# A change to a kernel

A Trainium2 kernel in Tile. Each change is traced through the code before it is run; then its result is given, and at the end why.

## The inputs

From the reference program:

~~~python
kernel_name = 'mk_flamingo_gated_d2_seqx_r2_5f9576'
~~~

The reference program's inputs, by name, type and shape:

~~~text
x: float32 [8, 100, 512]
ctx_1024: float32 [8, 722, 512]
mask_BxS2_ik0: int32 [8, 722]
g_xattn: float32 [2]
g_ffn: float32 [2]
L0_xattn_Wq: float32 [512, 512]
L0_xattn_bq: float32 [512]
L0_xattn_Wk: float32 [512, 512]
L0_xattn_bk: float32 [512]
L0_xattn_Wv: float32 [512, 512]
L0_xattn_bv: float32 [512]
L0_ffn_w1_w: float32 [2048, 512]
L0_ffn_w1_s: float32 [2048]
L0_ffn_w2_w: float32 [2048, 512]
L0_ffn_w2_s: float32 [2048]
L0_ffn_h1_w: float32 [2048, 2048]
L0_ffn_h1_s: float32 [2048]
L0_ffn_h2_w: float32 [2048, 2048]
L0_ffn_h2_s: float32 [2048]
L0_ffn_w3_w: float32 [512, 2048]
L0_ffn_w3_s: float32 [512]
L1_xattn_Wq: float32 [512, 512]
L1_xattn_bq: float32 [512]
L1_xattn_Wk: float32 [512, 512]
L1_xattn_bk: float32 [512]
L1_xattn_Wv: float32 [512, 512]
L1_xattn_bv: float32 [512]
L1_xattn_Wo: float32 [512, 512]
L1_xattn_bo: float32 [512]
L1_ffn_w_gate: float32 [2048, 512]
L1_ffn_w_up: float32 [2048, 512]
L1_ffn_w_down: float32 [512, 2048]
~~~

## The kernel

This version passes the check below. Parts that the changes do not touch are left out, as marked.

~~~python
import math
from contextlib import ExitStack
import concourse.bass as bass
import concourse.tile as tile
from concourse import mybir
from concourse._compat import with_exitstack
from concourse.masks import make_identity
F32 = mybir.dt.float32
F32R = mybir.dt.float32r
BF16 = mybir.dt.bfloat16
FP8 = mybir.dt.float8e4
I32 = mybir.dt.int32
U16 = mybir.dt.uint16
AF = mybir.ActivationFunctionType
ALU = mybir.AluOpType
AX = mybir.AxisListType
PSUM = bass.MemoryType.PSUM
ET = mybir.EngineType
ORDERED = {ET.PE, ET.DVE, ET.Activation, ET.Pool, ET.SP}
B, S, D = 8, 100, 512
SK = 722
H, W = 16, 32
T = B * S
P = 128
KC = D // P
HID = 2048
HC = HID // P
HALF = SK // 2
NK = 6
PARTS = ([(0, 384), (384, 338)], [(0, 362), (362, 360)])
SPLIT_PARTS = [(0, 242), (242, 240), (482, 240)]
KEYS = (
# ... lines 33 to 35 left out
TH, BH = T // 2, B // 2
EPS = 1e-5
MASK_C = 10000.0
MAGIC = 12582912.0
LOWEST = -3.0e38
HIGH = 1.0 - 2.0**-13
LEAP = 4096.0
BY_TANH = range(B - 3)
MM = 1.0 / 600
def flow(tc: tile.TileContext, a: dict, out: bass.AP, verdict):
    nc = tc.nc
    short = verdict is not None
    top = ExitStack()
    top.enter_context(tc.manual_schedule(engines=ORDERED))
    def pool(es, name, bufs=1, side="left", **kw):
        name = name if short else name + "_all"
        return es.enter_context(
            tc.tile_pool(name=name, bufs=bufs, side=side, reuse_waits="tile", **kw)
        )
    const = pool(top, "const")
    small = pool(top, "small", 4)
    rows = pool(top, "rows", 2)
    kv_even = pool(top, "kv_even")
    wts = pool(top, "wts")
    xts = pool(top, "xts")
    ps_sc = pool(top, "ps_sc", 4, space=PSUM)
    ps_p = pool(top, "ps_p", 2, space=PSUM)
    ps_t = pool(top, "ps_t", 2, space=PSUM)
    rooms = {}
    def load(name, shape, tag, home=const, src=None):
        t = home.tile(shape, F32, tag=tag, name=tag)
        nc.sync.dma_start(t, a[name] if src is None else src)
        return t
    def room(shape, name, dtype=F32):
        return wts.tile(shape, dtype, tag="w", name=name, bufs=3)
    def more_room(shape, name, dtype=F32):
        return rooms["more"].tile(shape, dtype, tag="w", name=name)
    def half_room(shape, name, dtype=F32):
        return wts.tile(shape, dtype, tag="half", name=name, bufs=2)
    def weights(src, shape, name):
        t = room(shape, name)
        nc.sync.dma_start(t, src)
        return t
    def in_halves(src, name):
        chunks = []
        for h in range(2):
            t = half_room([P, KC // 2, D], name)
            nc.sync.dma_start(t, src[:, h * KC // 2 : (h + 1) * KC // 2, :])
            chunks += [t[:, c, :] for c in range(KC // 2)]
        return chunks
    def four(tag, dtype=F32):
        return [xts.tile([P, TH], dtype, tag=f"{tag}{c}", name=f"{tag}{c}") for c in range(KC)]
    state = {"fill": iter(()), "owed": 0.0, "pace": 1.0, "spare": iter(())}
    def take(us):
        state["owed"] += us * state["pace"]
        while state["owed"] > 0:
            spent = next(state["fill"], None)
            if spent is None:
                state["owed"] = 0.0
                return
            state["owed"] -= spent
    def refill(made, pace=1.0):
        state["fill"] = made
        state["pace"] = pace
        state["owed"] = 0.0
    mv = const.tile([S, B, 2], F32, tag="mv", name="mv")
    def ln_stats(b):
        st = small.tile([S, 6], F32, tag="st", name="st")
        nc.vector.bn_stats(st, x[:, b, :])
        nc.vector.bn_aggr(mv[:, b, :], st)
    def ln_root(b0, b1, by_scalar=False):
        n = b1 - b0
        v = small.tile([S, n], F32, tag="ln_v", name="ln_v")
        nc.vector.tensor_scalar_add(v, mv[:, b0:b1, 1], EPS)
        r = small.tile([S, n], F32, tag="ln_r", name="ln_r")
        if by_scalar:
            nc.scalar.activation(r, v, AF.Sqrt)
            nc.vector.reciprocal(r, r)
        else:
            nc.gpsimd.tensor_tensor(r, v, root[:, :n], ALU.pow)
        return v, r
    def ln_rstd(v, r):
        n = v.shape[1]
        u = small.tile([S, n], F32, tag="ln_u", name="ln_u")
        nc.vector.tensor_mul(u, r, r)
        nc.vector.tensor_mul(u, u, v)
        nc.vector.tensor_scalar(u, u, -0.5, 1.5, ALU.mult, ALU.add)
        rstd = small.tile([S, n], F32, tag="ln_rstd", name="ln_rstd")
        nc.vector.tensor_mul(rstd, r, u)
        return rstd
    def ln_apply(dst, b, rstd):
        nc.vector.tensor_scalar(dst, x[:, b, :], mv[:, b, 0:1], rstd, ALU.subtract, ALU.mult)
    def ln_turned(h, by_scalar):
        rstd = ln_rstd(*ln_root(h * BH, (h + 1) * BH, by_scalar))
        def normal(i):
            xn = rows.tile([S, D], F32, tag="row", name="xn")
            ln_apply(xn, h * BH + i, rstd[:, i : i + 1])
            return xn
        xn = normal(0)
        yield None, None
        for i in range(BH):
            pt = ps_t.tile([P, KC, S], F32, tag="pst", name="ps_xn")
# ... lines 138 to 143 left out
    def load_ctx(i, part, beside=None):
        k0, kn = PARTS[i // B][part]
        t = rooms["ctx"].tile([P, KC, PARTS[0][0][1]], F32, tag="ctxT", name=f"ctxT{i}_{part}")
        if beside is None:
            nc.sync.dma_start(t[:, :, :kn], a["ctxT"][i % B][:, :, k0 : k0 + kn])
        else:
            for c in range(KC):
                nc.sync.dma_start(beside[0][:, c, :], beside[1][:, c, :])
                nc.sync.dma_start(t[:, c, :kn], a["ctxT"][i % B][:, c, k0 : k0 + kn])
        ctx_tiles[i, part] = t
    def split_ctx(i, part, idle=False):
        k0, kn = SPLIT_PARTS[part]
        sets = [
            rooms["ctx"].tile([P, KC, SPLIT_PARTS[0][1]], F32R, tag=t, name=t, bufs=2)
# ... lines 158 to 160 left out
        for half in range(2):
            cs = slice(half * KC // 2, (half + 1) * KC // 2)
            raw = rooms["ctx"].tile([P, KC // 2, SPLIT_PARTS[0][1]], F32, tag="ctx_raw", name="ctx_raw")
# ... lines 164 to 175 left out
        ctx_tiles[i, part] = sets
    def split_weights(src, rooms3, name, by_vector=True):
        raws = []
        for half in range(2):
            raw = half_room([P, KC // 2, D], name)
            nc.sync.dma_start(raw, src[:, half * KC // 2 : (half + 1) * KC // 2, :])
            raws.append(raw)
        sets = []
        yield sets
        halves = [slice(half * KC // 2, (half + 1) * KC // 2) for half in range(2)]
        sets += [home([P, KC, D], f"{name}_{t}", F32R) for home, t in zip(rooms3, "gm")]
        g, m = sets
        for cs, raw in zip(halves, raws):
# ... lines 189 to 217 left out
    def projections(i, wk, wv, bk, more):
        home = rooms["kv_odd"] if i % 2 else kv_even
        layer = i // B
        kT = home.tile([P, KC, SK], F32, tag="kT", name=f"kT{i}")
        v = [home.tile([P, NK, D // 2], F32, tag=f"v{h}", name=f"v{h}_{i}") for h in range(2)]
        if more and not layer:
            load_ctx(i + 1, 0)
        def make_split():
            for part, (k0, kn) in enumerate(SPLIT_PARTS):
# ... lines 227 to 231 left out
                for oc in range(KC):
                    ps = ps_p.tile([P, 512], F32, tag="ps", name="ps_k")
# ... lines 234 to 243 left out
                for half in range(2):
                    cols = slice(half * 256, (half + 1) * 256)
                    for kc, (r0, rn) in enumerate(KEYS[1]):
                        if not k0 <= r0 < k0 + kn:
                            continue
                        ps = ps_p.tile([P, 512], F32, tag="ps", name="ps_v")
# ... lines 250 to 257 left out
        def make():
            for part, (k0, kn) in enumerate(PARTS[layer]):
# ... lines 260 to 266 left out
                for oc, c in order:
                    if c == 0:
                        sums[oc] = home.tile([P, 512], F32, tag=tag, name="ps_k")
# ... lines 270 to 285 left out
                for kc, (r0, rn) in enumerate(KEYS[layer]):
                    if not k0 <= r0 < k0 + kn:
                        continue
                    ps = ps_p.tile([P, 512], F32, tag="ps", name="ps_v")
# ... lines 290 to 304 left out
    def queries(h, wq, bq, xT, dst, by_scalar=False):
# ... lines 306 to 313 left out
        for oc in range(KC):
            ps = ps_t.tile([P, 512], F32, tag="pst", name="ps_q")
# ... lines 316 to 327 left out
    def turned_room():
        return [
            rooms["pT"].tile([P, TH], F32, tag="pT", name="xT", bufs=6) for _ in range(KC)
        ]
    def attention(layer, kv, follow, qT, bias_of, between, beyond, wo, bv, bo, pick):
        gate = tg[:S, layer : layer + 1]
        def scores(b, oc, h, kT, bias, ps, m2):
            cols = slice(h * HALF, (h + 1) * HALF)
            q0 = b % BH * S
            sc = []
            for j in range(4):
                rs = slice(j * W, (j + 1) * W)
                t = ps_sc.tile([P, 512], F32, tag="sc", name="sc")
                nc.tensor.matmul(
                    t[:S, :HALF],
                    qT[b // BH][oc][rs, q0 : q0 + S],
                    kT[rs, oc, cols],
                    start=True,
                    stop=True,
                )
                sc.append(t)
            for j in range(4):
                nc.vector.tensor_tensor_reduce(
                    ps[j][:, cols],
                    sc[j][:S, :HALF],
                    bias[:, cols],
                    1.0,
                    LOWEST,
                    ALU.add,
                    ALU.max,
                    m2[:, j, h : h + 1],
                )
        def exponents(oc, ps, m2, sums):
            negm = small.tile([S, 4], F32, tag="negm", name="negm")
            nc.vector.reduce_max(negm, m2, axis=AX.X, negate=True)
            yield
            for j in range(4):
# ... lines 365 to 372 left out
        def turn(ps, c, vector):
            k0, kn = KEYS[layer][c]
            bank = ps_t.tile([P, 512], F32, tag="pst", name="ps_pT")
            pt = bank[:, : 4 * S].rearrange("p (j s) -> p j s", j=4)
            for j in range(4):
                nc.tensor.transpose(pt[:kn, j, :], ps[j][:, k0 : k0 + kn], ident[:S, :S])
            sb = rooms["pT"].tile([P, 4, S], F32, tag="pT", name="pT", bufs=6)
            if vector and c % 2:
                nc.vector.tensor_copy(sb[:kn], pt[:kn])
            else:
                nc.scalar.copy(sb[:kn], pt[:kn])
            return sb, bank[:, 4 * S : 5 * S]
        def values(oc, v, pT, o, oT):
            for c, (k0, kn) in enumerate(KEYS[layer]):
                for j in range(4):
                    cols = slice((4 * oc % 8 + j) * W, (4 * oc % 8 + j + 1) * W)
                    nc.tensor.matmul(
                        o[j * W : (j + 1) * W, :],
                        v[oc // 2][:kn, c, cols],
                        pT[c][:kn, j, :],
                        start=(c == 0),
                        stop=(c == NK - 1),
                    )
            nc.vector.tensor_copy(oT[:, oc, :], o)
        def finish(b, oT, sums):
            rinv = small.tile([S, H], F32, tag="rinv", name="rinv")
            nc.vector.reciprocal(rinv, sums)
            yield
            if wo is None:
                pt = ps_t.tile([P, 512], F32, tag="pst", name="ps_ob")
# ... lines 403 to 405 left out
                t = rows.tile([S, D], F32, tag="row", name="t")
# ... lines 407 to 409 left out
                    rinv.unsqueeze(2).to_broadcast([S, H, W]),
                    ALU.mult,
                )
                nc.vector.tensor_add(t, t, bv)
            else:
                pr = ps_t.tile([P, 512], F32, tag="pst", name="ps_rT")
                nc.tensor.transpose(pr[:H, :S], rinv, ident[:S, :S])
                yield
                rT = small.tile([H, S], F32, tag="rT", name="rT")
                nc.vector.tensor_copy(rT, pr[:H, :S])
                yield
                pt = ps_t.tile([P, KC, S], F32, tag="pst", name="ps_r")
                for c in range(KC):
                    nc.tensor.matmul(pt[:, c, :], pick[c // 2][:, c % 2, :, :], rT, start=True, stop=True)
                yield
                nc.vector.tensor_mul(oT, oT, pt)
                yield
                ps = ps_t.tile([P, 512], F32, tag="pst", name="ps_wo")
                for c in range(KC):
                    nc.tensor.matmul(
                        ps[:S, :], oT[:, c, :], wo[c], start=(c == 0), stop=(c == KC - 1)
                    )
                yield
                t = rows.tile([S, D], F32, tag="row", name="t")
                nc.vector.tensor_add(t, ps[:S, :], bo)
            yield
            nc.vector.scalar_tensor_tensor(x[:, b, :], t, gate, x[:, b, :], ALU.mult, ALU.add)
            ln_stats(b)
        held = None
        exps = ending = iter(())
        def settle():
            b0, oc0, v0, ps0, oT0, sums0 = held
            vector = layer == 0 or b0 < B - 1
            dealt = (0, 4) if vector else (0, 2, 4)
            got = []
            for c in range(NK):
                got.append(turn(ps0, c, vector))
                take(0.74)
                if c in dealt:
                    next(exps, None)
                next(state["spare"], None)
            values(oc0, v0, [g[0] for g in got], got[NK - 2][1], oT0)
            if oc0 < KC - 1:
                return iter(())
            end = finish(b0, oT0, sums0)
            next(end)
            return end
        nxt = kv
        for b in range(B):
            for _ in state["fill"]:
                pass
            kT, v = nxt[:2]
            nxt = follow(b)
            refill(nxt[2], 0.88 if layer and b < B - 1 else 1.0)
            bias = bias_of(b)
            sums = small.tile([S, H], F32, tag="sums", name="sums")
            if layer:
                oT = xts.tile([P, KC, S], F32, tag=f"xc{2 + b % 2}", name="oT")
            else:
                oT = rooms["oT"].tile([P, KC, S], F32, tag="oT", name="oT")
            for oc in range(KC):
                ps = [rooms["p"].tile([S, SK], F32, tag="p", name="p") for _ in range(4)]
                m2 = small.tile([S, 4, 2], F32, tag="m2", name="m2")
                scores(b, oc, 0, kT, bias, ps, m2)
                for i in range(5):
                    next(exps, None)
                    take(0.66)
                    if i:
                        next(ending, None)
                for _ in exps:
                    pass
                scores(b, oc, 1, kT, bias, ps, m2)
                exps = exponents(oc, ps, m2, sums)
                for _ in range(3):
                    take(0.73)
                    next(ending, None)
                for _ in ending:
                    pass
                next(exps)
                between(b, oc)
                if held is not None:
                    ending = settle()
                held = (b, oc, v, ps, oT, sums)
                beyond(b, oc)
        def last():
            for _ in exps:
                yield
            take(1.5)
            for _ in settle():
                yield
        return last()
    WT = F32R if short else F32
    COST = TH / 2400 * (1 if short else 4) + 0.016
    def block(src, shape, name):
        w = room(shape, name, WT)
        nc.gpsimd.dma_start(w, src)
        return w
    def split(two, cols, src):
        if short:
            nc.scalar.copy(two[0][:, cols], src)
            nc.vector.tensor_sub(two[1][:, cols], src, two[0][:, cols].bitcast(F32))
        else:
            nc.scalar.copy(two[0][:, cols], src)
    HI_LO = (("xa", "xc"), ("xb", "xa")) if short else (("xa",), ("xb",))
    def normalised(h, tags, by_scalar=False):
        xs = list(zip(*[four(t, WT) for t in tags]))
        for cols, pt in ln_turned(h, by_scalar):
            if pt is not None:
                for c in range(KC):
                    split(xs[c], cols, pt[:, c, :])
            yield xs
    def product(acc, w, ins):
        for c, two in enumerate(ins):
            for k, part in enumerate(two):
                nc.tensor.matmul(
                    acc[:, :TH],
                    w[:, c, :],
                    part,
                    start=(c == 0 and k == 0),
                    stop=(c == len(ins) - 1 and k == len(two) - 1),
                )
                if (c, k) < (len(ins) - 1, len(two) - 1):
                    yield COST
    def feed_forward(hf, xs, sets, work, hooks):
        everything = slice(0, TH)
        def parts(home, oc):
            tags = ("hi", "lo") if short else ("hi",)
            return [
                home(oc).tile([P, TH], WT, tag=f"{t}{oc}", name=f"{t}{oc}") for t in tags
            ]
        h = []
        for op in range(HC // 2):
            w = block(a["w12"][op], [P, 2, 2, KC, P], "w12")
            next(work[0], None)
            for j in range(2):
                oc = 2 * op + j
                acc = []
                for m in range(2):
                    acc.append(ps_sc.tile([P, 512], F32, tag="sc", name="ps_h"))
                    yield from product(acc[m], w[:, m, j, :, :], xs)
                    if m == 0:
                        g = homes[1, 0].tile([P, TH], F32, tag="g", name="g", bufs=2)
                        nc.scalar.activation(
                            g, acc[0][:, :TH], AF.Silu, scale=scales["w1_s"][:, oc : oc + 1]
                        )
                        yield COST
# ... lines 556 to 559 left out
                split(two, everything, g)
                h.append(two)
                yield COST
        for layer, m in enumerate(("h1", "h2")):
            outs = []
            for oc in range(HC):
                w = block(a[m + "_w"][oc], [P, HC, P], m)
                acc = ps_sc.tile([P, 512], F32, tag="sc", name="ps_h")
                yield from product(acc, w, h)
                g = homes[1, 0].tile([P, TH], F32, tag="g", name="g", bufs=2)
                nc.scalar.activation(
# ... lines 571 to 573 left out
                split(two, everything, g)
                outs.append(two)
                next(work[1 + layer], None)
                yield COST
            h = outs
            for _ in work[1 + layer]:
                pass
        hooks[0]()
        yT = four("xc")
        acc = [ps_sc.tile([P, 512], F32, tag="sc", name="ps_w3") for _ in range(KC)]
        for q in range(HC // KC):
            w = block(a["w3_w"][q], [P, KC, D], "w3")
            if q == HC // KC - 1:
                hooks[1]()
            for oc in range(KC):
                cols = slice(oc * P, (oc + 1) * P)
                for c in range(KC):
                    for k, part in enumerate(h[q * KC + c]):
# ... lines 592 to 596 left out
                        yield COST
                if q == HC // KC - 1:
                    nc.scalar.activation(
                        yT[oc], acc[oc][:, :TH], AF.Identity, scale=s3g[:, oc : oc + 1]
                    )
        hooks[2]()
        for i in range(BH):
            pt = ps_t.tile([P, 512], F32, tag="pst", name="ps_y")
# ... lines 605 to 613 left out
    def inspections():
        blocks = [a["w12"][i].rearrange("p a b c d -> p (a b c d)") for i in range(HC // 2)]
        blocks += [a[m][i].rearrange("p a b -> p (a b)") for m in ("h1_w", "h2_w") for i in range(HC)]
        blocks += [a["w3_w"][i].rearrange("p a b -> p (a b)") for i in range(HC // KC)]
        n = HID // 2
        blocks = [src[:, h * n : (h + 1) * n] for src in blocks for h in range(2)]
        home = rooms["seen"]
        seen = home.tile([P, n], I32, tag="seen", name="seen")
        part = home.tile([P, n], I32, tag="part", name="part")
        nc.gpsimd.memset(seen, 0)
        def fetch(src):
            w = home.tile([P, n], F32, tag="w_seen", name="w_seen", bufs=2)
            nc.gpsimd.dma_start(w, src)
            return w
# ... lines 628 to 636 left out
        worst = small.tile([P, 1], F32, tag="worst", name="worst")
        nc.vector.reduce_max(worst, seen, axis=AX.X)
        yield
        pt = ps_t.tile([P, 512], F32, tag="pst", name="ps_seen")
        nc.tensor.transpose(pt[:1, :P], worst, ident)
        most = small.tile([1, 1], F32, tag="most", name="most")
# ... lines 643 to 646 left out
    NAMES = ("w_gate", "w_up", "w_down")
    def mean_weights():
        for name in NAMES:
            sums = small.tile([P, 8], F32, tag="w_sums", name="w_sums")
            for i in range(8):
                w = half_room([P, HID // 2], name)
                cols = slice(i % 2 * HID // 2, (i % 2 + 1) * HID // 2)
                nc.sync.dma_start(w, a[name][i // 2][:, cols])
                yield
                nc.scalar.activation(w, w, AF.Abs, accum_out=sums[:, i : i + 1])
            yield
            row = small.tile([P, 1], F32, tag="w_row", name="w_row")
            nc.vector.reduce_sum(row, sums, axis=AX.X)
            yield
            tot = ps_t.tile([P, 512], F32, tag="pst", name="ps_mean")
            nc.tensor.matmul(tot[:, 0:1], ones, row, start=True, stop=True)
            mean = const.tile([P, 1], F32, tag=name + "_m", name=name + "_m")
            nc.vector.tensor_scalar(mean, tot[:, 0:1], 1.0 / (D * HID), 1e-5, ALU.mult, ALU.max)
            inv = const.tile([P, 1], F32, tag=name + "_i", name=name + "_i")
            nc.vector.reciprocal(inv, mean)
            quant[name] = mean, inv
        mg, mu, md = (quant[name][0] for name in NAMES)
        k = [const.tile([P, 1], F32, tag=f"q_k{i}", name=f"q_k{i}") for i in range(5)]
# ... lines 670 to 675 left out
    dram = top.enter_context(
        tc.tile_pool(name="dram" if short else "dram_all", bufs=1, space=bass.MemoryType.DRAM)
    )
    def quantise_weights():
        pieces = [(name, i) for name in NAMES for i in range(8)]
        for name in NAMES:
            quant[name] += (dram.tile([P, 4, HID], FP8, tag=name, name=name + "_dram"),)
        def fetch(name, i):
            w = half_room([P, HID // 2], name)
            cols = slice(i % 2 * HID // 2, (i % 2 + 1) * HID // 2)
            nc.sync.dma_start(w, a[name][i // 2][:, cols])
            return w, cols
        ahead = fetch(*pieces[0])
        yield
        for k, (name, i) in enumerate(pieces):
# ... lines 691 to 695 left out
            t = rows.tile([P, HID // 2], FP8, tag="row", name="w_small")
            nc.vector.tensor_scalar(t, w, 1.0, None, ALU.min, saturate=False)
            nc.sync.dma_start(quant[name][2][:, i // 2, cols], t)
            yield
    def fetch_quantised():
        for name in NAMES:
            t = more_room([P, 4, HID], name + "_q", FP8)
            nc.sync.dma_start(t, quant[name][2])
            quant[name] = quant[name][:2] + (t,)
    factors = const.tile([S, B, 3], F32, tag="factors", name="factors")
    turned_rows, roots = {}, {}
    def token_roots(b0, b1):
        v, r = ln_root(b0, b1)
        for b in range(b0, b1):
            roots[b] = v[:, b - b0 : b - b0 + 1], r[:, b - b0 : b - b0 + 1]
    def quantised_token_rows(b):
        k = quant["k"]
        rstd = ln_rstd(*roots[b])
        yield
        xn = rows.tile([S, D], F32, tag="row", name="xn4")
        ln_apply(xn, b, rstd)
        yield
        am = small.tile([S, 1], F32, tag="q_am", name="q_am")
        nc.vector.reduce_max(am, xn, axis=AX.X, apply_absolute_value=True)
        nc.vector.tensor_scalar_max(am, am, 1e-5)
        yield
        s = small.tile([S, 1], F32, tag="q_s", name="q_s")
        nc.vector.reciprocal(s, am)
        nc.vector.tensor_scalar_mul(s, s, 127.0)
        nc.vector.tensor_scalar(xn, xn, s, MAGIC, ALU.mult, ALU.add)
        yield
        xq = rows.tile([S, D], BF16, tag="xq", name="xq", bufs=1)
        nc.vector.tensor_scalar(xq, xn, MAGIC, 127.0, ALU.subtract, ALU.min)
        yield
        f = factors[:, b, :]
        if b in BY_TANH:
            nc.vector.tensor_mul(f[:, 0:1], am, k[0][:S])
            nc.vector.tensor_scalar(f[:, 1:2], am, am, k[1][:S], ALU.mult, ALU.mult)
        else:
            nc.vector.tensor_mul(f[:, 0:1], am, k[3][:S])
            nc.vector.tensor_mul(f[:, 1:2], am, k[4][:S])
        nc.vector.tensor_scalar_mul(f[:, 2:3], f[:, 1:2], 127.0)
        turned_rows[b] = xq
    def turn_token_rows(b):
        xq = turned_rows[b]
        pt = ps_t.tile([P, 8, S], BF16, tag="pst", name="ps_xq")
        for c in range(KC):
            nc.tensor.transpose(pt[:, c, :], xq[:, c * P : (c + 1) * P], ident_bf[:S, :S])
        if b % 2 == 0:
            turned_rows["pair"] = xts.tile([P, 2, KC, S], BF16, tag=f"xb{b // 2}", name="xqT")
        turned_rows[b] = turned_rows["pair"][:, b % 2]
        nc.scalar.copy(turned_rows[b], pt[:, :KC, :])
    def hidden_rows(b):
        xqT = turned_rows[b]
        h = room([S, HID], "hid")
        m4 = small.tile([S, 4], F32, tag="q_m4", name="q_m4")
        for oc in range(HID // 512):
            cols = slice(oc * 512, (oc + 1) * 512)
            acc = []
            for name, home, tag in (("w_gate", ps_sc, "sc"), ("w_up", ps_p, "ps")):
                ps = home.tile([P, 512], F32, tag=tag, name="ps_gu")
                acc.append(ps)
                for c in range(KC):
                    nc.tensor.matmul(
                        ps[:S, :],
                        xqT[:, c, :],
                        quant[name][2][:, c, cols],
                        start=(c == 0),
                        stop=(c == KC - 1),
                    )
                    if c < KC - 1:
                        yield STEP
                if len(acc) == 1:
                    g = rows.tile([S, 512], F32, tag="row", name="g4")
                    func = AF.Tanh if b in BY_TANH else AF.Silu
                    nc.scalar.activation(g, ps[:S, :], func, scale=factors[:, b, 0:1])
                    yield STEP
            if b in BY_TANH:
                nc.vector.scalar_tensor_tensor(g, g, 1.0, acc[0][:S, :], ALU.add, ALU.mult)
            nc.vector.tensor_mul(h[:, cols], g, acc[1][:S, :])
            nc.vector.reduce_max(
                m4[:, oc : oc + 1], h[:, cols], axis=AX.X, apply_absolute_value=True
            )
            yield STEP
        return h, m4
    STEP = D / 2400 + 0.002
    def quantised_hidden(b, h, m4):
        am = small.tile([S, 1], F32, tag="q_am", name="q_am")
        nc.vector.reduce_max(am, m4, axis=AX.X)
        nc.vector.tensor_scalar(am, am, factors[:, b, 1:2], 1e-5, ALU.mult, ALU.max)
        s = small.tile([S, 1], F32, tag="q_s", name="q_s")
        nc.vector.reciprocal(s, am)
        nc.vector.tensor_mul(s, s, factors[:, b, 2:3])
        fd = small.tile([S, 1], F32, tag="fd", name="fd")
        nc.vector.tensor_mul(fd, am, quant["k"][2][:S])
        hq = rooms["q2"].tile([S, HID], BF16, tag="hq", name="hq", bufs=2)
        engine = nc.gpsimd if b < B - 2 else nc.vector
        engine.tensor_scalar(h, h, s, MAGIC, ALU.mult, ALU.add)
        engine.tensor_scalar(hq, h, -MAGIC, 1.0, ALU.add, ALU.mult)
        return hq, fd
    def down_rows(b, hq, fd):
        hqT = rooms["q2"].tile([P, HC, S], BF16, tag="hqT", name="hqT", bufs=2)
        for q in range(2):
            pt = ps_t.tile([P, 8, S], BF16, tag="pst", name="ps_hq")
            for c in range(8):
                k = q * 8 + c
                nc.tensor.transpose(pt[:, c, :], hq[:, k * P : (k + 1) * P], ident_bf[:S, :S])
            nc.scalar.copy(hqT[:, q * 8 : (q + 1) * 8, :], pt)
            yield 0.5
        ps = ps_p.tile([P, 512], F32, tag="ps", name="ps_down")
        for c in range(HC):
            nc.tensor.matmul(
                ps[:S, :],
                hqT[:, c, :],
                quant["w_down"][2][:, c // KC, (c % KC) * D : (c % KC + 1) * D],
                start=(c == 0),
                stop=(c == HC - 1),
            )
            if c < HC - 1:
                yield STEP
        y = rows.tile([S, D], F32, tag="row", name="y4")
        nc.vector.scalar_tensor_tensor(y, ps[:S, :], fd, x[:, b, :], ALU.mult, ALU.add)
        nc.sync.dma_start(out[b], y)
        yield STEP
    def ffn_quantised():
        held = None
        for b in range(B - 1):
            h, m4 = yield from hidden_rows(b)
            now = quantised_hidden(b, h, m4)
            if held is not None:
                yield from down_rows(b - 1, *held)
            held = now
        yield from down_rows(B - 2, *held)
    left, right = ExitStack(), ExitStack()
    if short:
        rooms["seen"] = pool(left, "seen")
    masks = pool(left, "masks", 2)
    rooms["ctx"] = pool(left, "ctx0", 3)
    rooms["kv_odd"] = pool(right, "kv_odd0", side="right")
    rooms["p"] = pool(right, "p0", 8, side="right")
    rooms["pT"] = pool(right, "pT0", side="right")
    rooms["oT"] = pool(right, "oT0", 2, side="right")
    bk = load("L0_bk", [P, KC], "bk0")
    wk = room([P, KC, D], "wk0")
    load_ctx(0, 0, (wk, a["L0_Wk"]))
    wv = weights(a["L0_Wv"], [P, KC, D], "wv0")
    x = const.tile([S, B, D], F32, tag="x", name="x")
# ... lines 843 to 846 left out
    bq = load("L0_bq", [P, KC], "bq0")
    bv = load(None, [S, D], "brow", const, a["L0_bv"].partition_broadcast(S))
    gates = const.tile([P, 4], F32, tag="gates", name="gates")
    nc.sync.dma_start(gates[:, 0:2], a["g_xattn"].partition_broadcast(P))
    nc.sync.dma_start(gates[:, 2:4], a["g_ffn"].partition_broadcast(P))
    ident = const.tile([P, P], F32, tag="ident", name="ident")
    make_identity(nc, ident)
    ident_bf = const.tile([P, P], BF16, tag="ident_bf", name="ident_bf")
    nc.vector.tensor_copy(ident_bf, ident)
    ones = const.tile([P, P], F32, tag="ones", name="ones")
    nc.vector.memset(ones, 1.0)
    zero = const.tile([S, 1], F32, tag="zero", name="zero")
    nc.vector.memset(zero, 0.0)
    root = const.tile([S, BH], F32, tag="root", name="root")
    nc.vector.memset(root, -0.5)
    tg = const.tile([P, 4], F32, tag="tg", name="tg")
    def mask_bias(b):
        mf = masks.tile([S, SK], F32, tag="mask", name="mask")
# ... lines 865 to 872 left out
        mm = small.tile([S, 1], F32, tag="mask_m", name="mask_m")
# ... lines 874 to 877 left out
    biases = {}
    kv = projections(0, wk, wv, bk, True)
    refill(kv[2])
    qT = [four("xa"), four("xb")]
    for b in range(BH):
        ln_stats(b)
    made = queries(0, wq, bq, turned_room(), qT[0])
    next(made)
    take(19.5)
    for i, _ in enumerate(made):
        take(1.1)
        if i >= BH:
            ln_stats(i)
    made = queries(1, wq, bq, turned_room(), qT[1])
    next(made)
    take(2.2)
    for _ in made:
        take(1.1)
    nc.scalar.activation(tg, gates, AF.Tanh)
    for _ in mask_bias(0):
        pass
    wk1 = weights(a["L1_Wk"], [P, KC, D], "wk1")
    bk1 = load("L1_bk", [P, KC], "bk1")
    later = {}
    def follow0(b):
        if b + 1 < B:
            return projections(b + 1, wk, wv, bk, True)
        later["kv"] = projections(B, wk1, later["wv"], bk1, False)
        return later["kv"]
    entering = iter(())
    def between0(b, oc):
        nonlocal entering
        for _ in range(4 if 4 * (b * KC + oc) < 2 * (HC // 2 + 2 * HC + HC // KC) else 0):
            next(inspected, None)
        if (b, oc) in ((B - 1, KC - 3), (B - 1, KC - 2)):
            next(inspected, None)
        if oc == 1 and b + 1 < B:
            state["spare"] = mask_bias(b + 1)
            next(state["spare"])
        if oc == 2:
            for _ in state["spare"]:
                pass
        if (b, oc) == (B - 2, KC - 1):
            later["wv"] = weights(a["L1_Wv"], [P, KC, D], "wv1")
            entering = normalised(0, HI_LO[0])
    def beyond0(b, oc):
        if (b, oc) >= (B - 2, KC - 1):
            later["xs"] = next(entering)
    ending = attention(0, kv, follow0, qT, lambda b: biases[b], between0, beyond0, None, bv, None, None)
    for _ in inspected:
        pass
    for _ in state["fill"]:
        pass
    left.close()
    scales = {k: load(k, [P, HC], k) for k in ("w1_s", "w2_s", "h1_s", "h2_s")}
    s3g = load(None, [P, KC], "s3", const, a["w3_s"].rearrange("o (c p) -> p (o c)", p=P))
    nc.vector.tensor_scalar_mul(s3g, s3g, tg[:, 2:3])
    homes = {(1, 0): pool(left, "hidden1a")}
    def home_1(oc):
        return homes[1, 2 * oc // HC]
    def home_2(oc):
        return homes[2, 0]
    def nothing(*_):
        pass
    def second_tokens():
        for later["xs"] in normalised(1, HI_LO[1], True):
            yield
    means, quantising = mean_weights(), quantise_weights()
    def beside_first():
        for _ in range(HC // 4):
            for n in range(2):
                for _ in range(1 + n):
                    next(means)
                yield
    def beside_hidden():
        for i in range(HC):
            for _ in range(2 if i % 4 == 3 else 1):
                next(means, None)
            yield
    def beside_second():
        tokens = second_tokens()
        for i in range(HC):
            if i % 3 == 0:
                next(tokens, None)
            next(quantising)
            yield
        for _ in tokens:
            pass
# ... lines 966 to 974 left out
    for _ in ending:
# ... lines 976 to 979 left out
    for _ in state["fill"]:
        pass
    second = {}
    def second_queries():
        wq = in_halves(a["L1_Wq"], "wq1")
        bq = load("L1_bq", [P, KC], "bq1")
        second["bq"] = bq
        second["qT"] = [four("xb")]
        made = queries(0, wq, bq, four("xc"), second["qT"][0], True)
        next(made)
        yield
        yield
        yield from made
    def keys_ahead():
        second["wk"] = split_weights(a["L1_Wk"], [more_room] * 3, "wk1")
        next(second["wk"])
        yield
    def make_room():
        left.close()
        rooms["more"] = pool(left, "more", 3)
        rooms["ctx"] = pool(ctx1, "ctx1")
        for sets in second["wk"]:
            second["wk"] = sets
        split_ctx(B + 1, 0, True)
        second["wv"] = split_weights(a["L1_Wv"], [room] * 3, "wv1", False)
        next(second["wv"])
    def make_values():
        next(second["wv"])
    def make_more_room():
        right.close()
        rooms["kv_odd"] = pool(right, "kv_odd1", side="right")
        rooms["p"] = pool(right, "p1", 8, side="right")
        rooms["pT"] = pool(right, "pT1", side="right")
    def end_values():
        for sets in second["wv"]:
            second["wv"] = sets
    def after(*parts):
        for part in parts:
            yield from part
    ctx1 = ExitStack()
    refill(
        feed_forward(
            1,
            later["xs"],
            (home_2, home_1, home_2),
            (quantising, after(quantising, second_queries()), keys_ahead()),
            [make_room, make_values, make_more_room, end_values],
        )
    )
    for _ in state["fill"]:
        pass
    second["wq"] = in_halves(a["L1_Wq"], "wq1")
    wo = []
    bo = load(None, [S, D], "brow", const, a["L1_bo"].partition_broadcast(S))
    pick = []
    def output_bias():
        for g in range(2):
            t = xts.tile([H, 2, 4, W], F32, tag=f"xc{g}", name="pick")
# ... lines 1038 to 1043 left out
            )
            pick.append(t)
        bv = rows.tile([S, D], F32, tag="row", name="bv1")
        nc.sync.dma_start(bv, a["L1_bv"].partition_broadcast(S))
        wo.extend(in_halves(a["L1_Wo"], "wo1"))
        yield
        pt = ps_t.tile([P, KC, S], F32, tag="pst", name="ps_bvT")
        for c in range(KC):
            nc.tensor.transpose(pt[:, c, :], bv[:, c * P : (c + 1) * P], ident[:S, :S])
        bvr = rooms["pT"].tile([P, KC, S], F32, tag="pT", name="bvr", bufs=6)
        nc.vector.tensor_copy(bvr, pt)
        take(0.7)
        ps = ps_t.tile([P, 512], F32, tag="pst", name="ps_bv")
        for c in range(KC):
            nc.tensor.matmul(
                ps[:S, :], bvr[:, c, :], wo[c], start=(c == 0), stop=(c == KC - 1)
            )
        nc.vector.tensor_add(bo, ps[:S, :], bo)
        yield
    def follow1(b):
        if b + 1 < B:
            return projections(B + b + 1, second["wk"], second["wv"], bk1, b + 2 < B)
        ctx1.close()
        rooms["q2"] = pool(left, "q2")
        return None, None, ffn_quantised()
    outputs = output_bias()
    def between1(b, oc):
        if (b, oc) == (0, 0):
            second["qT"].append(four("xa"))
            for _ in queries(1, second["wq"], second["bq"], turned_room(), second["qT"][1], True):
                take(0.7)
        if b == 0 and oc < 2:
            next(outputs)
        if (b, oc) == (B - 2, KC - 1):
            fetch_quantised()
        if (b, oc) in rooting:
            token_roots(*rooting[b, oc])
        for _ in state["spare"]:
            pass
        if (b, oc) in turning:
            turn_token_rows(turning[b, oc] - 1)
        if (b, oc) in rounding:
            state["spare"] = quantised_token_rows(rounding[b, oc])
    rooting = {(3, 3): (0, 3), (4, 1): (3, 4), (5, 1): (4, 5), (6, 1): (5, 6), (7, 1): (6, 7)}
    rounding = {(4, 0): 0, (4, 2): 1, (5, 0): 2, (5, 2): 3, (6, 0): 4, (6, 2): 5, (7, 2): 6}
    turning = {(4, 2): 1, (5, 0): 2, (5, 2): 3, (6, 0): 4, (6, 2): 5, (7, 0): 6, (7, 3): 7}
    ending = attention(
        1,
        later["kv"],
        follow1,
        second["qT"],
        lambda b: zero.to_broadcast([S, SK]),
        between1,
        nothing,
        wo,
        None,
        bo,
        pick,
    )
    for _ in ending:
        take(1.1)
    token_roots(B - 1, B)
    for _ in quantised_token_rows(B - 1):
        take(0.8)
    turn_token_rows(B - 1)
    take(1.2)
    made = hidden_rows(B - 1)
    while True:
        try:
            next(made)
            take(0.1)
        except StopIteration as end:
            h, m4 = end.value
            break
    hq, fd = quantised_hidden(B - 1, h, m4)
    for _ in state["fill"]:
        pass
    for _ in down_rows(B - 1, hq, fd):
        pass
    for es in (left, right, top):
        es.close()
@with_exitstack
def flamingo_gated(ctx: ExitStack, tc: tile.TileContext, a: dict, out: bass.AP):
    nc = tc.nc
    keep = ctx.enter_context(tc.tile_pool(name="verdict", bufs=1))
    verdict = keep.tile([1, 1], I32, tag="verdict", name="verdict")
    flow(tc, a, out, verdict)
    general = nc.values_load(verdict[0:1, 0:1], min_val=0, max_val=1)
    with tc.If(general == 1):
        flow(tc, a, out, None)
def _layout(i):
    import numpy as np
    def square(w):
        return w.T.reshape(KC, P, D).transpose(1, 0, 2)
    def column(v):
        return v.reshape(-1, P).T
    def row(v):
        return v.reshape(1, -1)
    def paired(w):
        return w.reshape(HC // 2, 2, P, KC, P).transpose(0, 4, 1, 3, 2)
    def hidden(w):
        return w.reshape(HC, P, HC, P).transpose(0, 3, 2, 1)
    def back(w):
        return w.T.reshape(HC // KC, KC, P, D).transpose(0, 2, 1, 3)
    r = {
        "x": i["x"].transpose(1, 0, 2),
        "ctxT": i["ctx_1024"].transpose(0, 2, 1).reshape(B, KC, P, SK).transpose(0, 2, 1, 3),
        "mask": i["mask_BxS2_ik0"],
        "g_xattn": row(i["g_xattn"]),
        "g_ffn": row(i["g_ffn"]),
        "w12": np.stack([paired(i["L0_ffn_w1_w"]), paired(i["L0_ffn_w2_w"])], axis=2),
        "h1_w": hidden(i["L0_ffn_h1_w"]),
        "h2_w": hidden(i["L0_ffn_h2_w"]),
        "w3_w": back(i["L0_ffn_w3_w"]),
        "w3_s": row(i["L0_ffn_w3_s"]),
        "L1_Wo": square(i["L1_xattn_Wo"]),
        "L1_bo": row(i["L1_xattn_bo"]),
        "w_gate": i["L1_ffn_w_gate"].T.reshape(KC, P, HID),
        "w_up": i["L1_ffn_w_up"].T.reshape(KC, P, HID),
        "w_down": back(i["L1_ffn_w_down"]).reshape(HC // KC, P, HID),
    }
    for k in ("w1_s", "w2_s", "h1_s", "h2_s"):
        r[k] = column(i["L0_ffn_" + k])
    for layer in ("L0", "L1"):
# ... lines 1168 to 1170 left out
        r[f"{layer}_bk"] = column(i[f"{layer}_xattn_bk"])
        r[f"{layer}_bv"] = row(i[f"{layer}_xattn_bv"])
    return {k: np.ascontiguousarray(v) for k, v in r.items()}
def kernel(**inputs):
    import concourse.bacc as _bacc
    import numpy as np
    from concourse.bass_utils import run_bass_kernel_spmd as _run
    laid = _layout({k: np.asarray(v) for k, v in inputs.items()})
    nc = _bacc.Bacc("TRN2", target_bir_lowering=False, num_devices=1)
    arrays, args = {}, {}
    for name, v in laid.items():
        arrays[f"in_{name}"] = v
        args[name] = nc.dram_tensor(
            f"in_{name}", v.shape, mybir.dt.from_np(v.dtype), kind="ExternalInput"
        ).ap()
    out = nc.dram_tensor("out_0", (B, S, D), F32, kind="ExternalOutput").ap()
    with tile.TileContext(nc) as tc:
        flamingo_gated(tc, args, out)
    r = _run(nc, [arrays], core_ids=[0])
    return r.results[0]["out_0"]
~~~

## The check

Each version is built for the chip and then run in the instruction-level simulator with its race detector on. The run must end, and the outputs must be finite and agree with the reference within bounds. A version can fail by a data race, a semaphore race, a deadlock, NaN or inf, wrong values, a read of memory that it has not written, or a refusal by the build. The simulator fills memory that was never written with NaN and refuses most reads of bytes that still belong to an earlier tile. Tile gives a tile its slot at its first write; tiles of one tag take their slots in the order in which the code first writes them, while other ready work may be reordered; a deadlock over slots is found when the kernel is built.

## Change 1, to the kernel above

~~~diff
--- before.py
+++ after.py
@@ -86,10 +86,22 @@
     def four(tag, dtype=F32):
         return [xts.tile([P, TH], dtype, tag=f"{tag}{c}", name=f"{tag}{c}") for c in range(KC)]
     state = {"fill": iter(()), "owed": 0.0, "pace": 1.0, "spare": iter(())}
-    def take(us):
+    products = []
+    def next_product():
+        while products:
+            spent = next(products[0], None)
+            if spent is not None:
+                return spent
+            products.pop(0)
+        return None
+    def take(us, product=False):
         state["owed"] += us * state["pace"]
         while state["owed"] > 0:
-            spent = next(state["fill"], None)
+            spent = next_product() if product else None
+            if spent is None:
+                spent = next(state["fill"], None)
+            if spent is None:
+                spent = next_product()
             if spent is None:
                 state["owed"] = 0.0
                 return
@@ -416,7 +428,7 @@
                 nc.tensor.transpose(pr[:H, :S], rinv, ident[:S, :S])
                 yield
                 rT = small.tile([H, S], F32, tag="rT", name="rT")
-                nc.vector.tensor_copy(rT, pr[:H, :S])
+                nc.scalar.copy(rT, pr[:H, :S])
                 yield
                 pt = ps_t.tile([P, KC, S], F32, tag="pst", name="ps_r")
                 for c in range(KC):
@@ -429,10 +441,12 @@
                     nc.tensor.matmul(
                         ps[:S, :], oT[:, c, :], wo[c], start=(c == 0), stop=(c == KC - 1)
                     )
-                yield
+                if b < B - 1:
+                    yield
                 t = rows.tile([S, D], F32, tag="row", name="t")
                 nc.vector.tensor_add(t, ps[:S, :], bo)
-            yield
+            if wo is None or b < B - 1:
+                yield
             nc.vector.scalar_tensor_tensor(x[:, b, :], t, gate, x[:, b, :], ALU.mult, ALU.add)
             ln_stats(b)
         held = None
@@ -473,7 +487,7 @@
                 scores(b, oc, 0, kT, bias, ps, m2)
                 for i in range(5):
                     next(exps, None)
-                    take(0.66)
+                    take(0.66, True)
                     if i:
                         next(ending, None)
                 for _ in exps:
@@ -747,6 +761,9 @@
         nc.scalar.copy(turned_rows[b], pt[:, :KC, :])
     def hidden_rows(b):
         xqT = turned_rows[b]
+        if b == BY_TANH.stop:
+            t = small.tile([S, 1], F32, tag="silu", name="silu")
+            nc.scalar.activation(t, zero, AF.Silu)
         h = room([S, HID], "hid")
         m4 = small.tile([S, 4], F32, tag="q_m4", name="q_m4")
         for oc in range(HID // 512):
@@ -766,7 +783,7 @@
                     if c < KC - 1:
                         yield STEP
                 if len(acc) == 1:
-                    g = rows.tile([S, 512], F32, tag="row", name="g4")
+                    g = rooms["q2"].tile([S, 512], F32, tag="g4", name="g4", bufs=2)
                     func = AF.Tanh if b in BY_TANH else AF.Silu
                     nc.scalar.activation(g, ps[:S, :], func, scale=factors[:, b, 0:1])
                     yield STEP
@@ -793,15 +810,18 @@
         engine.tensor_scalar(h, h, s, MAGIC, ALU.mult, ALU.add)
         engine.tensor_scalar(hq, h, -MAGIC, 1.0, ALU.add, ALU.mult)
         return hq, fd
-    def down_rows(b, hq, fd):
-        hqT = rooms["q2"].tile([P, HC, S], BF16, tag="hqT", name="hqT", bufs=2)
+    def turn_hidden(b, hq):
+        hqT = rooms["q2"].tile([P, HC, S], BF16, tag="hqT", name="hqT", bufs=4)
         for q in range(2):
             pt = ps_t.tile([P, 8, S], BF16, tag="pst", name="ps_hq")
             for c in range(8):
                 k = q * 8 + c
                 nc.tensor.transpose(pt[:, c, :], hq[:, k * P : (k + 1) * P], ident_bf[:S, :S])
             nc.scalar.copy(hqT[:, q * 8 : (q + 1) * 8, :], pt)
+            turned_rows[b, "hidden"] = hqT
             yield 0.5
+    def down_rows(b, fd):
+        hqT = turned_rows[b, "hidden"]
         ps = ps_p.tile([P, 512], F32, tag="ps", name="ps_down")
         for c in range(HC):
             nc.tensor.matmul(
@@ -820,12 +840,18 @@
     def ffn_quantised():
         held = None
         for b in range(B - 1):
-            h, m4 = yield from hidden_rows(b)
-            now = quantised_hidden(b, h, m4)
-            if held is not None:
-                yield from down_rows(b - 1, *held)
-            held = now
-        yield from down_rows(B - 2, *held)
+            made = hidden_rows(b)
+            for k in range(4 * 8):
+                yield next(made)
+                if k == 23 and held is not None:
+                    yield from turn_hidden(b - 1, held[0])
+                    products.append(down_rows(b - 1, held[1]))
+            try:
+                next(made)
+            except StopIteration as end:
+                h, m4 = end.value
+            held = quantised_hidden(b, h, m4)
+        later["rows"] = held
     left, right = ExitStack(), ExitStack()
     if short:
         rooms["seen"] = pool(left, "seen")
@@ -1104,7 +1130,7 @@
         take(1.1)
     token_roots(B - 1, B)
     for _ in quantised_token_rows(B - 1):
-        take(0.8)
+        take(1.0, True)
     turn_token_rows(B - 1)
     take(1.2)
     made = hidden_rows(B - 1)
@@ -1118,7 +1144,19 @@
     hq, fd = quantised_hidden(B - 1, h, m4)
     for _ in state["fill"]:
         pass
-    for _ in down_rows(B - 1, hq, fd):
+    while next_product() is not None:
+        pass
+    hq6, fd6 = later["rows"]
+    for _ in turn_hidden(B - 2, hq6):
+        pass
+    made = down_rows(B - 2, fd6)
+    for _ in range(HC // 2):
+        next(made)
+    for _ in turn_hidden(B - 1, hq):
+        pass
+    for _ in made:
+        pass
+    for _ in down_rows(B - 1, fd):
         pass
     for es in (left, right, top):
         es.close()
~~~

### Trace

1. Hunks in order.
   - `take` gains `product` and a `products` list.
   - `finish`: the `rT` copy moves to ScalarE, and two yields go for `b == B - 1`.
   - The five `take(0.66)` pass True.
   - `hidden_rows` gains a `silu` tile [S,1]; `g4` moves from `rows` to `q2`, bufs 2.
   - `down_rows` splits into `turn_hidden` (`hqT` bufs 4) and `down_rows(b, fd)`.
   - `ffn_quantised` drives `hidden_rows` by 32 nexts and queues `down_rows` in `products`.
   - The tail uses `take(1.0, True)`, then drains fill, then products, then rows 6 and 7.

2. `rT`: does ScalarE legally read `pr`? The PSUM page of the Trainium skill lets ScalarE read PSUM, and the destination is SBUF fp32. For b = 7 the dropped yields only shift trace points; Tile still orders `ps`, `t`, and `x`. The `silu` tile reads `zero`, memset at the start, and nobody reads the result. Closed.

3. Does `range(4 * 8)` match `hidden_rows`? Per `oc`: gate yields 3 in the matmuls and 1 after `g`; up yields 3, then one final yield. That is 8, times 4 = 32. The 33rd `next` raises StopIteration carrying `(h, m4)`. At k = 23 the name `held` is the previous row's pair, and `turned_rows[b, "hidden"]` is set before `down_rows` starts. Closed.

4. Does fill reach a row before it is turned? STEP = 512/2400 + 0.002 = 0.2153.
   - H0 is 6.89 us of fill, and H1 to H6 take 7.89 each (two 0.5 turns included).
   - Ends: H0 6.89, H1 14.78, H2 22.67, H3 30.56, H4 38.45, H5 46.34, H6 54.23.
   - `products` receives row 0 at 13.06, row 1 at 20.95, row 2 at 28.84, row 3 at 36.73, row 4 at 44.62, row 5 at 52.51.
   - During b = 7 the pace is 1.0, and each `oc` takes 5*0.66 + 3*0.73 + 6*0.74 = 9.93.
   - oc 0: fill at 9.9. oc 1: nothing is queued for most of the window, fill near 19.9. oc 2: the True window of 3.3 goes to row 0's product, fill near 26.5. oc 3: the window goes to row 1, fill near 33.1.
   - Row 6 is turned at (7,3), with fill near 28.7, long before 46.34. Closed.

5. How far are the products after that? One `down_rows` has 15 + 1 = 16 steps, 3.445 us. Each 3.3 window gives 15 or 16 steps, so about 30 to 32 are done after oc 3: row 0 finished, row 1 finished or nearly so. In `last()` every take is without True, so only fill moves: `take(1.5)`, 4.44 in `settle`, four yields of `finish` at 1.1, plus the leftover `exps` yields. The yields of `exponents` are partly left out; two to five leftovers put fill near 45.6 to 48.9.

6. Then `quantised_token_rows(7)` has five yields at `take(1.0, True)`: 5 us, about 23 product steps. The total is 53 to 55 steps. Rows 0, 1 and 2 need 48, so row 3's `down_rows` has issued about 5 to 7 of its 16 matmuls. Its `ps_down` is open and its reader `scalar_tensor_tensor(y, ps[:S, :], fd, ...)` is not yet issued. `take(1.2)` then goes to fill, giving about 46.8 to 50.1, inside H6.

7. Next comes `hidden_rows(B - 1)` with `take(0.1)` after each next. This take has no True, so it advances H6 while fill lasts; 3.2 us leaves fill near 50 to 53.3, short of 54.23. Row 3's product does not move. How many `ps_p` tiles are then open, with two slots?
   - `ps_down` of row 3: open throughout.
   - up tile of H7: open from call 5 to call 8 of each eight.
   - up tile of H6: open for three of its steps, and H6 moves about 0.46 step per H7 call, so it stays open for about 6.5 calls.
   - H7's gap without an up tile is five calls (8 to 12), shorter than 6.5, so the two up phases overlap.
   Three `ps_p` tiles are wanted at once. The third's first matmul waits for a release; both holders need matmuls issued later on TensorE. The kernel orders PE by `manual_schedule(engines=ORDERED)`, and the skill's TensorE page says matmuls start and complete in program order. Neither can pass the waiting one.

8. Could free-slot choice rescue step 7? Without interleaved products, one `ps_p` tile comes from fill and one from H7: two open, two slots. With three simultaneously unfinished no choice of slot helps. The suspicion holds.

9. A second count, independent of the PSUM phase: `fd` is in `small` with 4 slots per tag. `quantised_hidden(B - 1, ...)` writes fd7 before `for _ in state["fill"]`. At that point fd3, fd4 and fd5 are unread, since row 3 is mid-product and rows 4 and 5 are queued. With fd7 that is four. Draining fill ends H6 and writes fd6, a fifth. The earliest reader, row 3's `scalar_tensor_tensor`, is issued only in `while next_product() is not None`, later on the ordered VectorE queue. fd6 on VectorE waits for a later VectorE instruction: a cycle.

10. `hqT`, 4 slots: rows 1 to 4 are live near fill 44.6, and rows 3 to 5 at the end; this fits. `g4` with 2 slots: H6 and H7 each hold one, read in their own up step; this fits. `y4` in `rows` is written and sent out in one step. `hid` has three slots for the rows in flight. These close.

11. Weighing: operands are legal and the row data arrives in time. The new lifetimes are the trouble: a suspended `ps_down` beside two suspended up tiles in two slots, met first, and then five live `fd` tiles in four slots. Both are cycles between ordered queues and should be found when slots are assigned at build. The remaining doubt is the hidden yield count of `exponents`, which shifts fill by a few microseconds without removing the excess over the range tried. The forecast is a deadlock.

Verdict before the run: it deadlocks (chance of passing: 8 in 100).

### Result

The version deadlocked.

~~~text
DeadlockException: Deadlock detected!
Tile ps_gu_16783 (needed by I-16784, InstMatmult from kernel.py::776) is waiting for a slot of tag 'ps' of pool 'ps_p' (bufs=2); all of that tag's slots are held by ps_down_16711, ps_gu_16781.
If the tiles on a line above must be live at the same time, raise bufs= for their tag or give some of them another tag.
  line 1225, in kernel: with tile.TileContext(nc) as tc:
~~~

## Trying a fix

Step 7 found it: ps_down_16711 is the suspended product, ps_gu_16781 and the waiting ps_gu_16783 the two interleaved hidden rows' up tiles, against bufs=2 of ps_p. Draining products before hidden_rows(B - 1) finishes the open ps_down and also removes step 9's surplus fd tiles.

~~~diff
--- before.py
+++ after.py
@@ -1134,4 +1134,6 @@
     turn_token_rows(B - 1)
     take(1.2)
+    while next_product() is not None:
+        pass
     made = hidden_rows(B - 1)
     while True:
~~~

With no product suspended, rows 6 and 7 hold at most two up tiles in ps_p; a product can restart there only once the fill has ended. The drained rows have read their fd, so at most fd4 to fd7 remain, four in four slots. The drain adds y4 tiles, each written and sent in one step. The remaining risk is an fd count before the drain, where row 1's product may end one step late, or a fault not yet shown. Chance of passing: 85 in 100.

The patched version passed the check.

The pass confirms that finishing the queued products before `made = hidden_rows(B - 1)` removes the deadlock; the patched version was not run on a chip. The patch cures the fault for the check. It gives up issuing row 7's hidden matmuls ahead of the drained products. The run does not show whether step 9's `fd` count alone would have failed. The four `fd` slots leave no room to spare before the drain; a larger `bufs` would add it.

## Why change 1 failed

A tile's slot is freed only after its last use, and on engines that `manual_schedule(engines=ORDERED)` keeps in program order a matmul that waits for a slot holds back the later matmuls that would free one. The message gives the waiting tile and the two holders; the fixed order comes from that line of code.

In the earlier kernel `down_rows` ran inside `ffn_quantised`, in sequence with its `hidden_rows`. The fill thus held one `ps` tile at most, and the last row one more.

On a chip. The build stops while the instructions are being ordered, so no program exists and nothing reaches a chip.

The trace in hindsight. Steps 6 and 7 decided it, and they hold: a product left part way through stands beside two overlapping up tiles. The message does not print the rows, so that they are rows 3, 6 and 7 rests on the count.

The fill figures in steps 5 to 7 and 9 rest on a guess of two to five leftover yields in `exponents`, which is partly left out. Step 9 says that row 5 is queued when `fd` of row 7 is written. By steps 4 and 7 that holds only where the fill is past 52.51, and over most of the range row 5's product is not yet queued. Its `fd` is unread either way, so the count of five stands.

Step 9's second fault, five live `fd` tiles in four slots, is not shown by any run. The patched version leaves `fd` at four slots and passes, but its drain also lets the queued rows read their `fd` before row 7's is written. The result settles the doubt about the three `ps` tiles, not the one about `fd`.

To carry over. When a change lets a generator stay suspended or queued between the first write of a tile and its last use, count the open tiles of each tag over all generators that can be suspended or queued together, including per-row scalars such as `fd`, against `bufs` on engines kept in program order.
